# A change to a kernel

A Trainium2 kernel in raw Bass. Each change is traced through the code before it is run; then its result is given, and at the end why.

## The inputs

From the reference program:

~~~python
kernel_name = 'mk_lm_tower_d1_tok_ids768_r4_d6cb73'
~~~

The reference program's inputs, by name, type and shape:

~~~text
x: int32 [16, 128]
L0_tok_emb: float32 [8000, 192]
L0_tok_norm_w: float32 [2, 192]
L0_tok_in_proj_w: float32 [2, 192, 768]
L0_tok_conv_w: float32 [2, 384, 1, 4]
L0_tok_conv_b: float32 [2, 384]
L0_tok_x_proj_w: float32 [2, 384, 44]
L0_tok_dt_proj_w: float32 [2, 12, 384]
L0_tok_dt_proj_b: float32 [2, 384]
L0_tok_A_log: float32 [2, 384, 16]
L0_tok_D: float32 [2, 384]
L0_tok_out_proj_w: float32 [2, 384, 192]
L0_attn_w_qkv: float32 [192, 576]
L0_attn_w_proj: float32 [192, 192]
L0_attn_b_proj: float32 [192]
L0_ffn_w_in: float32 [1024, 192]
L0_ffn_g_in: float32 [192]
L0_ffn_w_out: float32 [192, 512]
L0_ffn_g_out: float32 [512]
~~~

## The kernel

This version passes the check below. Parts that the changes do not touch are left out, as marked.

~~~python
from contextlib import ExitStack
import concourse.bass as bass
from concourse import mybir
ALU = mybir.AluOpType
ACT = mybir.ActivationFunctionType
AX_X = mybir.AxisListType.X
F32 = mybir.dt.float32
BF16 = mybir.dt.bfloat16
I32 = mybir.dt.int32
U32 = mybir.dt.uint32
P = 128
SEQ, LEN = 16, 128
VOCAB, D = 8000, 192
KH, KP = 2, 96
NL = 2
DI, CI = 384, 3
NS = 16
TAPS = 4
R = 12
NG, SG = 4, 4
GT = SG * LEN
B_AT, C_AT, DT_AT, ONE_AT, XM = 0, 32, 64, 76, 80
HEADS, HD = 12, 16
JH, CH = 4, 3
HS = 32
F = 512
FC = F // P
EPS_RMS, EPS_LN, EPS_FFN, EPS_Q = 1e-5, 1e-5, 1e-6, 1e-5
QMAX = 127.0
RNE = 12582912.0
LOG_MAX = 88.7
UNDERFLOW = -104.0
DECAYING = NS - 1
DVE_U, PE_U, ACT_U = 12, 2, 4
NJ = NL * NG
T_BANK = 0
X_BANK = 2
Z_BANK = 5
XP_BANK, S_BANKS = 5, (6, 5, 6)
BC_BANK = 7
COUNT_BANK = 6
def build(nc, ids, emb, norm_w, in_w, conv_w, conv_b, x_w, dt_w, dt_b, a_log, d_skip, out_w,
          w_qkv, w_proj, b_proj, ffn_in_t, g_in, ffn_out_t, g_out, out):
    with ExitStack() as ctx:
        def sb(name, shape, dt=F32):
            return ctx.enter_context(nc.sbuf_tensor(name, shape, dt))
        def sem(name):
            return ctx.enter_context(nc.semaphore(name))
        bank = ctx.enter_context(nc.psum_tensor("bank", [P, 8, GT], F32))
        ident = sb("ident", [P, P])
        ident_b = sb("ident_b", [P, P], BF16)
        ones = sb("ones", [P, P])
# ... lines 53 to 57 left out
        win = sb("win", [KP, NL, KH, 2 * DI])
        wx = sb("wx", [P, NL, CI, XM])
        wdt = sb("wdt", [P, NL, DI])
        wout = sb("wout", [P, NL, CI, D])
        nw = sb("nw", [KP, NL + 1, KH])
        cw = sb("cw", [P, NL, CI, TAPS])
        cb = sb("cb", [P, NL, CI])
        dskip = sb("dskip", [P, NL, CI])
        decay = sb("decay", [P, NL, CI, NS])
        wqk = sb("wqk", [KP, KH, 2, HEADS, HS])
        wv = sb("wv", [KP, KH, D])
        wpr = sb("wpr", [P, CH, D])
        bpr = sb("bpr", [P, D])
        gin = sb("gin", [P, D])
        gout = sb("gout", [P, F])
        wq1 = sb("wq1", [KP, KH, 2 * F], BF16)
        wq2 = sb("wq2", [P, FC, D], BF16)
        wsum = sb("wsum", [P, 2])
        wmean = sb("wmean", [P, 2])
        winv = sb("winv", [P, 2])
# ... lines 78 to 106 left out
        def rows(buf):
            return buf.rearrange("p c g t -> p (c g t)")
# ... lines 109 to 111 left out
        at = 2 * JH * CH * P
# ... lines 113 to 118 left out
        win_f = du_row[0:KP, 0:KH * 2 * F]
        wout_f = du_row[:, KH * 2 * F:KH * 2 * F + FC * D]
# ... lines 121 to 127 left out
        q2t = ring[:, 3 * F:3 * F + FC * P].bitcast(BF16).rearrange("p (b n) -> p b n", b=2)
        amax1, amax2, step1, step2, deq1, deq2, ssq = (
            sb(n, [P, SEQ]) for n in ("amax1", "amax2", "step1", "step2", "deq1", "deq2", "ssq"))
        ld_ids, ld_w = sem("ld_ids"), sem("ld_w")
        gathered = [sem(f"gathered{g}") for g in range(NG)]
        const_ready, ident_zero, pad_ready, prep, rate_step = (
            sem(n) for n in ("const_ready", "ident_zero", "pad_ready", "prep", "rate_step"))
# ... lines 135 to 137 left out
        x_ready, z_ready, tap0, conv, sz_ready = (sem(n) for n in ("x_ready", "z_ready", "tap0", "conv", "sz_ready"))
# ... lines 139 to 156 left out
        ld_f, wstep, wsum_ready, wtot_ready = (sem(n) for n in ("ld_f", "wstep", "wsum_ready", "wtot_ready"))
# ... lines 158 to 161 left out
            sem(n) for n in ("rnd1", "rnd2", "q2_ready", "q2t_ready", "q2t_out", "dn_ready", "h_out"))
        stored = sem("stored")
        block = ctx.enter_context(nc.Block())
        LOADS = 16 * 19
        PREP = 4
        def seqs(ap):
            return ap.rearrange("p (s t) -> p s t", t=LEN)
        def norm_act(act, t):
            for g in range(NG):
                for k in range(KH):
                    act.wait_ge(tr_ready, t * 8 + 2 * g + k + 1)
                    nc.scalar.activation(xt[:, k, g, :], bank[0:KP, T_BANK + k, :], ACT.Identity,
                                         scale=nw[:, t, k:k + 1]).then_inc(xt_ready, 1)
        def norm_pe(pe, t):
            for g in range(NG):
                pe.wait_ge(xs_ready, t * 16 + 4 * g + 4)
                pe.wait_ge(xt_ready, t * 8 + 2 * g)
                for k in range(KH):
                    for j in range(SG):
                        last = nc.tensor.transpose(bank[0:KP, T_BANK + k, j * LEN:(j + 1) * LEN],
                                                   xs[:, g * SG + j, k * KP:(k + 1) * KP], ident[:, :])
                    last.then_inc(tr_ready, 1)
        def norm_pool(pool, t):
            for g in range(NG):
                s = slice(g * SG, (g + 1) * SG)
                pool.wait_ge(ms_ready, t * 16 + 4 * g + 4)
                nc.gpsimd.tensor_tensor(rstd[:, s], ms[:, s], neg_half[:, s], ALU.pow).then_inc(rstd_ready, 1)
        def variances(dve, t, g, mul, add, h_ready, h_count):
            base = (t - NL) * NG * 2 * SG
            dve.wait_ge(h_ready, h_count)
            for s in range(g * SG, (g + 1) * SG):
                nc.vector.bn_stats(bst[:, s, :], h[:, s, :]).then_inc(nstep, 1)
            dve.wait_ge(nstep, base + g * (2 * SG) + SG)
            for s in range(g * SG, (g + 1) * SG):
                nc.vector.bn_aggr(mv[:, s, :], bst[:, s, :]).then_inc(nstep, 1)
            dve.wait_ge(nstep, base + g * (2 * SG) + 2 * SG)
            nc.vector.tensor_scalar(ms[:, g * SG:(g + 1) * SG], mv[:, g * SG:(g + 1) * SG, 1], mul, add,
                                    ALU.mult, ALU.add).then_inc(ms_ready, SG)
        def normalise(dve, t, g):
            dve.wait_ge(rstd_ready, t * NG + g + 1)
            for s in range(g * SG, (g + 1) * SG):
                nc.vector.tensor_scalar(xs[:, s, :], h[:, s, :], mv[:, s, 0:1], rstd[:, s:s + 1],
                                        ALU.subtract, ALU.mult).then_inc(xs_ready, 1)
        def square_y(act, s):
            act.wait_ge(y_done, s + 1)
            act.wait_ge(ssq_ready, s)
            nc.scalar.activation(sqj[:, :], y[:, s, :], ACT.Square, accum_out=ssq[:, s:s + 1]).then_inc(ssq_ready, 1)
        @block.sync
        def _(sp):
            sp.dma_start(idi[:, :], ids).then_inc(ld_ids, 16)
            sp.dma_start(win[:, :, :, :], in_w.rearrange("l (k p) n -> p l k n", p=KP)).then_inc(ld_w, 16)
            sp.dma_start(wout[:, :, :, :], out_w.rearrange("l (c p) n -> p l c n", p=P)).then_inc(ld_w, 16)
            sp.dma_start(wdt[DT_AT:DT_AT + R, :, :], dt_w.rearrange("l r n -> r l n")).then_inc(ld_w, 16)
            sp.dma_start(wdt[ONE_AT:ONE_AT + 1, :, :], dt_b.rearrange("(a l) n -> a l n", a=1)).then_inc(ld_w, 16)
            sp.dma_start(wv[:, :, :], w_qkv.rearrange("(k p) n -> p k n", p=KP)[:, :, 2 * D:3 * D]).then_inc(ld_w, 16)
            sp.dma_start(win_f.rearrange("p (k n) -> p k n", k=KH), ffn_in_t.rearrange("(k p) n -> p k n", p=KP))\
                .then_inc(ld_f, 16)
            sp.dma_start(wout_f.rearrange("p (c n) -> p c n", c=FC), ffn_out_t.rearrange("(c p) n -> p c n", p=P))\
                .then_inc(ld_f, 16)
            sp.dma_start(gout[:, :], g_out.rearrange("(a n) -> a n", a=1).broadcast_to([P, F])).then_inc(ld_f, 16)
            sp.wait_ge(pad_ready, 4)
            for j in range(JH):
                sp.dma_start(wpr[j * HS:j * HS + HD, :, :],
                             w_proj.rearrange("(c j d) n -> j d c n", j=JH, d=HD)[j]).then_inc(ld_w, 16)
            for at, src, n in ((B_AT, R, NS), (C_AT, R + NS, NS), (DT_AT, 0, R)):
                sp.dma_start(wx[:, :, :, at:at + n], x_w[:, :, :, src:src + n]).then_inc(ld_w, 16)
            for k in range(KH):
                for half in range(2):
                    sp.dma_start(wqk[:, k, half, :, 0:HD],
                                 w_qkv[k * KP:(k + 1) * KP, half * D:(half + 1) * D].rearrange("p (h d) -> p h d", d=HD)
                                 ).then_inc(ld_f, 16)
            for g in range(NG):
                sp.wait_ge(h_out, (g + 1) * SG)
                sp.dma_start(out[g * SG:(g + 1) * SG].rearrange("s t d -> t s d"),
                             h[:, g * SG:(g + 1) * SG, :]).then_inc(stored, 16)
            sp.wait_ge(stored, 16 * NG)
        @block.scalar
        def _(act):
            act.dma_start(decay[:, :, :, :], a_log).then_inc(ld_w, 16)
            act.dma_start(cw[:, :, :, :], conv_w).then_inc(ld_w, 16)
            act.dma_start(cb[:, :, :], conv_b).then_inc(ld_w, 16)
            act.dma_start(nw[:, 0:NL, :], norm_w).then_inc(ld_w, 16)
            act.dma_start(dskip[:, :, :], d_skip).then_inc(ld_w, 16)
            act.dma_start(bpr[:, :], b_proj.rearrange("(a n) -> a n", a=1).broadcast_to([P, D])).then_inc(ld_w, 16)
            act.dma_start(gin[:, :], g_in.rearrange("(a n) -> a n", a=1).broadcast_to([P, D])).then_inc(ld_w, 16)
            act.wait_ge(rate_step, 1)
            nc.scalar.activation(decay[:, :, :, :], decay[:, :, :, :], ACT.Exp).then_inc(rate_step, 1)
            act.wait_ge(const_ready, 7)
            act.wait_ge(prep, PREP)
            def take_xp(j):
                act.wait_ge(xp_ready, j + 1)
                if j >= 2:
                    act.wait_ge(c_ready, j - 1)
                    act.wait_ge(scan_pe, (j - 1) * DECAYING * PE_U)
                nc.scalar.activation(dbl[:, j % 2, :], bank[0:XM, XP_BANK, :], ACT.Identity,
                                     bias=ident[0:XM, ONE_AT:ONE_AT + 1]).then_inc(dbl_ready, 1)
            def first_tap(j, c):
                act.wait_ge(x_ready, 3 * j + c + 1)
                if j >= NG:
                    act.wait_ge(o_ready, 2 * (j - NG) + 2)
                nc.scalar.activation(xc[:, c, j % NG, :], bank[:, X_BANK + c, :], ACT.Identity,
                                     scale=cw[:, j // NG, c, TAPS - 1:TAPS],
                                     bias=cb[:, j // NG, c:c + 1]).then_inc(tap0, 1)
            def softplus_start(j):
                for c in range(CI):
                    act.wait_ge(s_ready, 3 * j + c + 1)
                    nc.scalar.activation(dl[:, c, j % NG, :], bank[:, S_BANKS[c], :], ACT.Abs).then_inc(abs_done, 1)
                    if j:
                        act.wait_ge(delta_ready, 3 * (j - 1) + c + 1)
                    nc.scalar.activation(relu_s[:, c, :], bank[:, S_BANKS[c], :], ACT.Relu).then_inc(relu_done, 1)
                for c in range(CI):
                    act.wait_ge(abs_done, 3 * j + c + 1)
                    nc.scalar.activation(dl[:, c, j % NG, :], dl[:, c, j % NG, :], ACT.Exp,
                                         scale=-1.0).then_inc(exp_done, 1)
            def softplus_log(j):
                for c in range(CI):
                    act.wait_ge(err_done, 3 * j + c + 1)
                    nc.scalar.activation(dl[:, c, j % NG, :], dl[:, c, j % NG, :], ACT.Ln, bias=1.0).then_inc(ln_done, 1)
            def silus(j):
                for c in range(CI):
                    act.wait_ge(z_ready, 3 * j + c + 1)
                    nc.scalar.activation(sz[:, c, j % NG, :], bank[:, X_BANK + c, :], ACT.Silu).then_inc(sz_ready, 1)
                for c in range(CI):
                    act.wait_ge(conv, 9 * j + 6 + c + 1)
                    nc.scalar.activation(xc[:, c, j % NG, :], xc[:, c, j % NG, :], ACT.Silu).then_inc(u_ready, 1)
            def take_xt(j, k):
                act.wait_ge(tr_ready, 2 * j + k + 1)
                if j >= 2:
                    act.wait_ge(z_ready, 3 * (j - 1))
                nc.scalar.activation(xtr[:, j % 2, k, :], bank[0:KP, T_BANK + k, :], ACT.Identity,
                                     scale=nw[:, j // NG, k:k + 1]).then_inc(xt_ready, 1)
            def decays(j):
                act.wait_ge(delta_ready, 3 * j + 3)
                act.wait_ge(scan_done, 3 * j)
                act.wait_ge(scan_dve, j * DECAYING * DVE_U)
                for c in range(CI):
                    nc.scalar.activation(seqs(da[:, c, :])[:, :, 1:], seqs(dl[:, c, j % NG, :])[:, :, 1:], ACT.Exp,
                                         scale=decay[:, j // NG, c, 0:1]).then_inc(da_ready, 1)
            def take_b(j):
                act.wait_ge(b_ready, j + 1)
                act.wait_ge(bx_ready, 3 * j)
                nc.scalar.activation(b_row, bank[:, BC_BANK, :], ACT.Copy).then_inc(b_out, 1)
            def take_g(j):
                act.wait_ge(g_ready, j + 1)
                act.wait_ge(flag_ready, j + 1)
                act.wait_ge(t_ready, 3 * j)
                nc.scalar.activation(g_row, bank[:, BC_BANK, :], ACT.Identity,
                                     scale=memless[:, j % 2:j % 2 + 1]).then_inc(g_out_s, 1)
# ... lines 310 to 348 left out
                    take_xt(j + 1, 1)
                if j < NJ:
                    silus(j)
            norm_act(act, NL)
            for g in range(NG):
                for c in range(CH):
                    act.wait_ge(k_ready, 3 * g + c + 1)
                    nc.scalar.activation(sz[:, c, g, :], bank[:, Z_BANK + c, :], ACT.Copy).then_inc(k_out, 1)
                for b in range(2):
                    act.wait_ge(v_ready, 2 * g + b + 1)
                    s = g * SG + 2 * b
                    nc.scalar.activation(va[:, s:s + 2, :, 0:HD], bank[:, T_BANK + b, 0:2 * D]
                                         .rearrange("p (s h w) -> p s h w", s=2, h=HEADS), ACT.Copy).then_inc(v_out, 1)
            def take_sums(s):
                act.wait_ge(pv_ready, s + 1)
                if s >= 2:
                    act.wait_ge(pj_ready, s - 1)
                nc.scalar.activation(nm[:, s % 2, :], bank[:, 6, 0:CH * P], ACT.Copy).then_inc(sums_out, 1)
            for s in range(SEQ):
                act.wait_ge(score_ready, s + 1)
# ... lines 369 to 376 left out
            for g in range(NG):
                for k in range(KH):
                    act.wait_ge(qt_ready, 2 * g + k + 1)
                    nc.scalar.activation(qxt[:, k, g, :], bank[0:KP, T_BANK + k, 0:GT // 2].bitcast(BF16),
                                         ACT.Copy).then_inc(qxt_ready, 1)
            for s in range(SEQ):
                act.wait_ge(up_ready, s + 1)
# ... lines 384 to 390 left out
            for s in range(SEQ):
# ... lines 392 to 394 left out
                nc.scalar.activation(q2t[:, s % 2, :], bank[:, 6 + s % 2, 0:FC * P // 2].bitcast(BF16),
                                     ACT.Copy).then_inc(q2t_out, 1)
        @block.tensor
        def _(pe):
            pe.wait_ge(const_ready, 7)
            pe.wait_ge(ld_w, LOADS)
            pe.wait_ge(prep, PREP)
            pe.wait_ge(wsum_ready, 2)
            nc.tensor.matmul(bank[:, Z_BANK, 0:2], ones[:, :], wsum[:, :], start=True, stop=True).then_inc(wtot_ready, 1)
            pe.wait_ge(wstep, 4)
            def turn_in(j, k):
                pe.wait_ge(xs_ready, 4 * j + 4)
                if j:
                    pe.wait_ge(xt_ready, 2 * (j - 1) + k + 1)
                if j >= NG:
                    pe.wait_ge(h_added, 2 * (j - NG) + k + 1)
                for i in range(SG):
                    last = nc.tensor.transpose(bank[0:KP, T_BANK + k, i * LEN:(i + 1) * LEN],
                                               xsr[:, j % 2, i, k * KP:(k + 1) * KP], ident[:, :])
                last.then_inc(tr_ready, 1)
            def project_in(j, half, c):
                pe.wait_ge(xt_ready, 2 * j + 2)
                if half == 0 and j:
                    pe.wait_ge(sz_ready, 3 * (j - 1) + c + 1)
                if half == 1:
                    pe.wait_ge(conv, 9 * j + 6 + c + 1)
                m = (half * CI + c) * P
                for k in range(KH):
                    last = nc.tensor.matmul(bank[:, X_BANK + c, :], win[:, j // NG, k, m:m + P], xtr[:, j % 2, k, :],
                                            start=(k == 0), stop=(k == KH - 1))
                last.then_inc((x_ready, z_ready)[half], 1)
            def project_x(j):
                pe.wait_ge(u_ready, 3 * j + 3)
                if j:
                    pe.wait_ge(relu_done, 3 * (j - 1) + 2)
                for c in range(CI):
                    last = nc.tensor.matmul(bank[0:XM, XP_BANK, :], wx[:, j // NG, c, :], xc[:, c, j % NG, :],
                                            start=(c == 0), stop=(c == CI - 1))
                last.then_inc(xp_ready, 1)
            def project_steps(j):
                pe.wait_ge(dbl_ready, j + 1)
                for c in range(CI):
                    if c == 0:
                        pe.wait_ge(flag_ready, j)
                        pe.wait_ge(relu_done, 3 * j)
                    elif c == 1:
                        pe.wait_ge(bc_ready, j + 1)
                    else:
                        pe.wait_ge(relu_done, 3 * j + 1)
                    nc.tensor.matmul(bank[:, S_BANKS[c], :], wdt[DT_AT:DT_AT + R + 1, j // NG, c * P:(c + 1) * P],
                                     dbl[DT_AT:DT_AT + R + 1, j % 2, :], start=True, stop=True).then_inc(s_ready, 1)
            def spread_b(j):
                pe.wait_ge(p_done, 3 * j)
                nc.tensor.matmul(bank[:, BC_BANK, :], picked0[B_AT:B_AT + NS, :], dbl[B_AT:B_AT + NS, j % 2, :],
                                 start=True, stop=True).then_inc(b_ready, 1)
            def spread_g(j):
                pe.wait_ge(b_out, j + 1)
                nc.tensor.matmul(bank[:, BC_BANK, :], not_first[:, :], bc[:, j % 2, :],
                                 start=True, stop=True).then_inc(g_ready, 1)
            def spread_c(j):
                pe.wait_ge(g_out_s, j + 1)
                nc.tensor.matmul(bank[:, BC_BANK, :], picked0[C_AT:C_AT + NS, :], dbl[C_AT:C_AT + NS, j % 2, :],
                                 start=True, stop=True).then_inc(c_ready, 1)
            def states_pe(j):
# ... lines 459 to 462 left out
                with pe.Else():
                    pe.wait_ge(p_done, 3 * j + 3)
                    pe.wait_ge(relu_done, 3 * min(j + 2, NJ))
                    with pe.Fori(1, NS) as n:
                        q = n + (j * DECAYING - 1)
                        pe.wait_ge(scan_act, q * ACT_U + 1)
                        pe.wait_ge(scan_dve, q * DVE_U)
                        for at, b in ((B_AT, BC_BANK), (C_AT, XP_BANK)):
                            nc.tensor.matmul(bank[:, b, :], picked[at:at + NS, :], dbl[at:at + NS, j % 2, :],
                                             start=True, stop=True).then_inc(scan_pe, 1)
                    pe.wait_ge(scan_dve, (j + 1) * DECAYING * DVE_U)
            def count_below(j):
                pe.wait_ge(below_ready, j + 1)
                pe.wait_ge(relu_done, 3 * j + 3)
                nc.tensor.matmul(bank[:, COUNT_BANK, 0:1], ones[:, :], below[:, j % 2:j % 2 + 1],
                                 start=True, stop=True).then_inc(count_ready, 1)
            def project_out(j):
                pe.wait_ge(gated, 3 * j + 3)
                pe.wait_ge(xt_ready, 2 * min(j + 4, NJ))
                if j >= 1:
                    pe.wait_ge(h_added, 2 * j)
                for b in range(2):
                    for i in range(2):
                        for c in range(CI):
                            t0 = (2 * b + i) * LEN
                            last = nc.tensor.matmul(bank[:, T_BANK + b, i * D:(i + 1) * D],
                                                    xc[:, c, j % NG, t0:t0 + LEN], wout[:, j // NG, c, :],
                                                    start=(c == 0), stop=(c == CI - 1))
                    last.then_inc(o_ready, 1)
            turn_in(0, 0)
            turn_in(0, 1)
            for j in range(NJ + 2):
# ... lines 495 to 516 left out
                if j < NJ:
                    for c in range(CI):
                        project_in(j, 1, c)
                if 1 <= j <= NJ:
                    count_below(j - 1)
            norm_pe(pe, NL)
            for g in range(NG):
                pe.wait_ge(xt_ready, NL * 8 + 2 * g + 2)
                pe.wait_ge(q_out, 3 * g)
                pe.wait_ge(k_out, 3 * g)
                for half, ready in ((0, q_ready), (1, k_ready)):
                    for c in range(CH):
# ... lines 529 to 532 left out
                        last.then_inc(ready, 1)
                pe.wait_ge(xt_ready, NL * 8 + 8)
                pe.wait_ge(v_out, 2 * g)
                for b in range(2):
# ... lines 537 to 542 left out
            def scores(s):
                pe.wait_ge(sq_ready, 4 * s)
                g, t0 = s // SG, (s % SG) * LEN
                for c in range(CH):
                    for j in range(JH):
                        r = slice(j * HS, j * HS + HD)
                        last = nc.tensor.matmul(bank[:, X_BANK + j, c * P:(c + 1) * P], sz[r, c, g, t0:t0 + LEN],
                                                xc[r, c, g, t0:t0 + LEN], start=True, stop=True)
                last.then_inc(score_ready, 1)
            def values(s):
                pe.wait_ge(sq_ready, 4 * s + 4)
                pe.wait_ge(sums_out, s)
                for c in range(CH):
                    cols = slice(c * P, (c + 1) * P)
                    heads = va[:, s, c * JH:(c + 1) * JH, :].rearrange("p h w -> p (h w)")
                    nc.tensor.matmul(bank[:, 6, cols], heads, ones[:, :], start=True, stop=False)
                    for j in range(JH):
                        last = nc.tensor.matmul(bank[j * HS:(j + 1) * HS, 6, cols], va[:, s, c * JH + j, :],
                                                sq[:, s % 2, j, cols], start=False, stop=True)
                last.then_inc(pv_ready, 1)
            def denominators(s):
                pe.wait_ge(sums_out, s + 1)
                pe.wait_ge(rden_ready, s)
                nc.tensor.matmul(bank[:, 7, 0:CH * P], spread_sum, nm[:, s % 2, :], start=True,
                                 stop=True).then_inc(den_ready, 1)
            def project(s):
                pe.wait_ge(ov_ready, s + 1)
                if s >= 2:
                    pe.wait_ge(h_att, s - 1)
                for c in range(CH):
                    last = nc.tensor.matmul(bank[:, T_BANK + s % 2, 0:D], nm[:, s % 2, c * P:(c + 1) * P], wpr[:, c, :],
                                            start=(c == 0), stop=(c == CH - 1))
                last.then_inc(pj_ready, 1)
# ... lines 576 to 607 left out
            def turn_hidden(s):
                pe.wait_ge(q2_ready, s + 1)
                if s >= 2:
                    pe.wait_ge(q2t_out, s - 1)
                tb = bank[:, 6 + s % 2, 0:FC * P // 2].bitcast(BF16)
                for c in range(FC):
                    last = nc.tensor.transpose(tb[:, c * P:(c + 1) * P], q2[:, s, c * P:(c + 1) * P], ident_b[:, :])
                last.then_inc(q2t_ready, 1)
# ... lines 616 to 627 left out
        def _(pool):
# ... lines 629 to 648 left out
            def scale_h(j):
                pool.wait_ge(ms_ready, 4 * j + 4)
                t = slice(j % NG * SG, (j % NG + 1) * SG)
                nc.gpsimd.tensor_tensor(rstd[:, t], ms[:, t], neg_half[:, t], ALU.pow).then_inc(rstd_ready, 1)
            scale_h(0)
            for j in range(NJ + 2):
# ... lines 655 to 666 left out
                if j >= 2:
                    i = j - 2
                    for c in range(CI):
                        pool.wait_ge(p_done, 3 * i + c + 1)
                        pool.wait_ge(ud_done, 3 * i + c + 1)
                        nc.gpsimd.tensor_tensor(yv[:, c, :], yv[:, c, :], bx[:, c, :], ALU.add).then_inc(yv_done, 1)
                if 1 <= j <= NJ:
                    i, g = j - 1, (j - 1) % NG
                    for c in range(CI):
                        pool.wait_ge(ln_done, 3 * i + c + 1)
                        nc.gpsimd.tensor_tensor(dl[:, c, g, :], dl[:, c, g, :], du[:, c, g, :],
                                                ALU.subtract).then_inc(log_done, 1)
                    for c in range(CI):
                        pool.wait_ge(delta_ready, 3 * i + c + 1)
                        nc.gpsimd.tensor_tensor(du[:, c, g, :], dl[:, c, g, :], xc[:, c, g, :], ALU.mult).then_inc(du_ready, 1)
            norm_pool(pool, NL)
            for g in range(NG):
                pool.wait_ge(xs_ready, NL * SEQ + 4 * g + 4)
                tiles = h[:, g * SG:(g + 1) * SG, :]
                nc.gpsimd.tensor_tensor(tiles, tiles, bpr[:, :].rearrange("p (o n) -> p o n", o=1)
                                        .broadcast_to([P, SG, D]), ALU.add).then_inc(biased, 1)
            norm_pool(pool, NL + 1)
            for s in range(SEQ):
                pool.wait_ge(ssq_ready, s + 1)
                nc.gpsimd.tensor_tensor(y[:, s, :], y[:, s, :], gout[:, :], ALU.mult).then_inc(t_done, 1)
                if s % SG == SG - 1:
                    t = slice(s + 1 - SG, s + 1)
                    pool.wait_ge(f2step, (s // SG) * 6 + 1)
                    nc.gpsimd.tensor_tensor(ssq[:, t], ssq[:, t], neg_half[:, t], ALU.pow).then_inc(rr_ready, 1)
        @block.vector
        def _(dve):
            nc.vector.memset(wx[:, :, :, :], 0.0).then_inc(pad_ready, 1)
            nc.vector.memset(wqk[:, :, :, :, :], 0.0).then_inc(pad_ready, 1)
            nc.vector.memset(wpr[:, :, :], 0.0).then_inc(pad_ready, 1)
            nc.vector.memset(nw[:, NL, :], 1.0).then_inc(pad_ready, 1)
            nc.vector.memset(wsum[:, :], 0.0).then_inc(wstep, 1)
            nc.vector.memset(not_first[:, :], 1.0).then_inc(prep, 1)
            dve.wait_ge(ld_ids, 16)
            nc.vector.tensor_copy(idf[:, :], idi[:, :]).then_inc(idf_ready, 1)
            dve.wait_ge(idf_ready, 1)
            nc.vector.tensor_scalar(idn[:, :], idf[:, :], 0.0, float(VOCAB), ALU.is_lt, ALU.mult).then_inc(idf_ready, 1)
            dve.wait_ge(idf_ready, 2)
            nc.vector.tensor_tensor(idn[:, :], idf[:, :], idn[:, :], ALU.add).then_inc(idf_ready, 1)
            dve.wait_ge(idf_ready, 3)
            nc.vector.tensor_scalar(idx[:, :], idn[:, :], 0.0, float(VOCAB - 1), ALU.max, ALU.min).then_inc(idx_ready, 1)
            dve.wait_ge(const_ready, 3)
            dve.wait_ge(ld_w, LOADS)
            nc.vector.tensor_scalar(decay[:, :, :, :], decay[:, :, :, :], LOG_MAX, None, ALU.min).then_inc(rate_step, 1)
            nc.vector.memset(seqs(arena[:, CI * GT:2 * CI * GT])[:, :, 0:1], 0.0).then_inc(prep, 1)
            dve.wait_ge(rate_step, 2)
            nc.vector.tensor_scalar(decay[:, :, :, :], decay[:, :, :, :], -1.0, None, ALU.mult).then_inc(prep, 1)
            dve.wait_ge(prep, 1)
            nc.vector.memset(not_first[0:1, :], 0.0).then_inc(prep, 1)
            dve.wait_ge(wstep, 1)
            dve.wait_ge(ld_f, 16 * 7)
            nc.vector.tensor_reduce(wsum[0:KP, 0:1], win_f, AX_X, ALU.add, apply_absolute_value=True).then_inc(wsum_ready, 1)
            nc.vector.tensor_reduce(wsum[:, 1:2], wout_f, AX_X, ALU.add, apply_absolute_value=True).then_inc(wsum_ready, 1)
            dve.wait_ge(wtot_ready, 1)
            for j, count in ((0, 2 * F * D), (1, D * F)):
                nc.vector.tensor_scalar(wmean[:, j:j + 1], bank[:, Z_BANK, j:j + 1], 1.0 / count, EPS_Q,
                                        ALU.mult, ALU.max).then_inc(wstep, 1)
            dve.wait_ge(wstep, 3)
            nc.vector.reciprocal(winv[:, :], wmean[:, :]).then_inc(wstep, 1)
            dve.wait_ge(wstep, 4)
            for j, w in ((0, win_f), (1, wout_f)):
                n = KP if j == 0 else P
                nc.vector.tensor_scalar(w, w, winv[0:n, j:j + 1], RNE, ALU.mult, ALU.add).then_inc(wstep, 1)
            dve.wait_ge(wstep, 6)
            for w in (win_f, wout_f):
                nc.vector.tensor_scalar(w, w, RNE, 1.0, ALU.subtract, ALU.min).then_inc(wstep, 1)
            dve.wait_ge(wstep, 8)
            nc.vector.tensor_scalar(wq1[:, :, :].rearrange("p k n -> p (k n)"), win_f, -1.0, None, ALU.max).then_inc(wstep, 1)
            nc.vector.tensor_scalar(wq2[:, :, :].rearrange("p c n -> p (c n)"), wout_f, -1.0, None, ALU.max).then_inc(wstep, 1)
            dve.wait_ge(wstep, 10)
            def mean_square(j):
                g = j % NG
                dve.wait_ge(gathered[g], 16 * SG)
                if j >= NG:
                    dve.wait_ge(h_added, 2 * (j - NG) + 2)
                if j >= 2:
                    dve.wait_ge(tr_ready, 2 * (j - 2) + 2)
                for i in range(SG):
                    t = g * SG + i
                    nc.vector.tensor_tensor_reduce(xsr[:, j % 2, i, :], h[:, t, :], h[:, t, :], 1.0 / D, EPS_RMS,
                                                   ALU.mult, ALU.add, ms[:, t:t + 1]).then_inc(ms_ready, 1)
            def scale(j):
                dve.wait_ge(rstd_ready, j + 1)
                for i in range(SG):
                    t = j % NG * SG + i
                    nc.vector.tensor_scalar(xsr[:, j % 2, i, :], h[:, t, :], rstd[:, t:t + 1], None,
                                            ALU.mult).then_inc(xs_ready, 1)
            def b_times_c(j):
                dve.wait_ge(dbl_ready, j + 1)
                if j >= 2:
                    dve.wait_ge(g_ready, j - 1)
                nc.vector.tensor_tensor(bc[:, j % 2, :], dbl[B_AT:B_AT + NS, j % 2, :],
                                        bank[C_AT:C_AT + NS, XP_BANK, :], ALU.mult).then_inc(bc_ready, 1)
            def error(j):
                g = j % NG
                for c in range(CI):
                    dve.wait_ge(exp_done, 3 * j + c + 1)
                    if j >= NG:
                        dve.wait_ge(t_ready, 3 * (j - NG) + 3)
                    nc.vector.tensor_scalar(du[:, c, g, :], dl[:, c, g, :], 1.0, None, ALU.add).then_inc(u1_done, 1)
                for c in range(CI):
                    dve.wait_ge(u1_done, 3 * j + c + 1)
                    nc.vector.scalar_tensor_tensor(du[:, c, g, :], du[:, c, g, :], 1.0, dl[:, c, g, :],
                                                   ALU.subtract, ALU.subtract).then_inc(err_done, 1)
            def convolve(j):
                for tap in range(1, TAPS):
                    for c in range(CI):
                        if tap == 1:
                            dve.wait_ge(tap0, 3 * j + c + 1)
                        else:
                            dve.wait_ge(conv, 9 * j + 3 * (tap - 2) + c + 1)
                        acc = seqs(xc[:, c, j % NG, :])[:, :, tap:]
                        nc.vector.scalar_tensor_tensor(
                            acc, seqs(bank[:, X_BANK + c, :])[:, :, 0:LEN - tap],
                            cw[:, j // NG, c, TAPS - 1 - tap:TAPS - tap], acc, ALU.mult, ALU.add).then_inc(conv, 1)
# ... lines 786 to 842 left out
            def gate(j):
                g = j % NG
                dve.wait_ge(scan_dve, (j + 1) * DECAYING * DVE_U)
                for c in range(CI):
                    dve.wait_ge(yv_done, 3 * j + c + 1)
                    nc.vector.tensor_tensor(xc[:, c, g, :], sz[:, c, g, :], yv[:, c, :], ALU.mult).then_inc(gated, 1)
            def raise_flag(j):
                dve.wait_ge(count_ready, j + 1)
                nc.vector.tensor_scalar(flag[:, j % 2:j % 2 + 1], bank[0:1, COUNT_BANK, 0:1], P - 0.5, None,
                                        ALU.is_ge).then_inc(raise_step, 1)
                dve.wait_ge(raise_step, j + 1)
                nc.vector.tensor_scalar(memless[:, j % 2:j % 2 + 1], bank[:, COUNT_BANK, 0:1], P - 0.5, None,
                                        ALU.is_ge).then_inc(flag_ready, 1)
            def add_h(j):
                for b in range(2):
                    dve.wait_ge(o_ready, 2 * j + b + 1)
                    t = j % NG * SG + 2 * b
                    tiles = h[:, t:t + 2, :]
                    nc.vector.tensor_tensor(tiles, tiles, bank[:, T_BANK + b, 0:2 * D]
                                            .rearrange("p (j n) -> p j n", n=D), ALU.add).then_inc(h_added, 1)
# ... lines 863 to 883 left out
                    add_h(j - 2)
                if 1 <= j <= NJ:
                    raise_flag(j - 1)
            for g in range(NG):
                variances(dve, NL, g, 1.0, EPS_LN, h_added, NL * 8)
            for g in range(NG):
                normalise(dve, NL, g)
            dve.wait_ge(du_ready, NL * 12)
            nc.vector.memset(va[:, :, :, HD:HS], 0.0).then_inc(ones_col, 1)
            nc.vector.tensor_copy(spread_sum.rearrange("p (j w) -> p j w", w=HS),
                                  ident[:, :].rearrange("p (j w) -> p j w", w=HS)[:, :, HD:HD + 1]
                                  .broadcast_to([P, JH, HS])).then_inc(ones_col, 1)
            dve.wait_ge(ones_col, 2)
            nc.vector.memset(va[:, :, :, HD:HD + 1], 1.0).then_inc(ones_col, 1)
            for g in range(NG):
                for c in range(CH):
                    dve.wait_ge(q_ready, 3 * g + c + 1)
                    nc.vector.tensor_copy(xc[:, c, g, :], bank[:, X_BANK + c, :]).then_inc(q_out, 1)
            def head_outputs(s):
                dve.wait_ge(den_ready, s + 1)
                dve.wait_ge(ov_ready, s)
                nc.vector.reciprocal(rd, bank[:, 7, 0:CH * P]).then_inc(rden_ready, 1)
                dve.wait_ge(rden_ready, s + 1)
                nc.vector.tensor_tensor(nm[:, s % 2, :], nm[:, s % 2, :], rd, ALU.mult).then_inc(ov_ready, 1)
            def add_attention(s):
                dve.wait_ge(biased, s // SG + 1)
                dve.wait_ge(pj_ready, s + 1)
                nc.vector.tensor_tensor(h[:, s, :], h[:, s, :], bank[:, T_BANK + s % 2, 0:D], ALU.add).then_inc(h_att, 1)
            def gain_and_largest(g):
                t = slice(g * SG, (g + 1) * SG)
                dve.wait_ge(xs_ready, (NL + 1) * SEQ + 4 * g + 4)
                nc.vector.tensor_tensor(xs[:, t, :], xs[:, t, :], gin[:, :].rearrange("p (o n) -> p o n", o=1)
                                        .broadcast_to([P, SG, D]), ALU.mult).then_inc(fstep, 1)
                dve.wait_ge(fstep, g * 5 + 1)
                nc.vector.tensor_reduce(amax1[:, t], xs[:, t, :], AX_X, ALU.max, apply_absolute_value=True).then_inc(fstep, 1)
            def round_input(g):
                t = slice(g * SG, (g + 1) * SG)
                dve.wait_ge(fstep, g * 5 + 2)
                nc.vector.tensor_scalar(amax1[:, t], amax1[:, t], EPS_Q, None, ALU.max).then_inc(fstep, 1)
                dve.wait_ge(fstep, g * 5 + 3)
                nc.vector.reciprocal(step1[:, t], amax1[:, t]).then_inc(fstep, 1)
                nc.vector.tensor_scalar(deq1[:, t], amax1[:, t], wmean[:, 0:1], 1.0 / QMAX, ALU.mult, ALU.mult).then_inc(fstep, 1)
                dve.wait_ge(fstep, g * 5 + 5)
                nc.vector.tensor_scalar(step1[:, t], step1[:, t], QMAX, None, ALU.mult).then_inc(rnd1, 1)
                dve.wait_ge(rnd1, g * 5 + 1)
                for s in range(g * SG, (g + 1) * SG):
                    nc.vector.tensor_scalar(xs[:, s, :], xs[:, s, :], step1[:, s:s + 1], RNE, ALU.mult, ALU.add).then_inc(rnd1, 1)
            def norm_input(g, step):
                if step == 0:
                    variances(dve, NL + 1, g, 1.0 + EPS_FFN, EPS_FFN * EPS_LN, h_att, (g + 1) * SG)
                elif step == 1:
                    normalise(dve, NL + 1, g)
                elif step == 2:
                    gain_and_largest(g)
                else:
                    round_input(g)
# ... lines 940 to 953 left out
            def hidden(s):
                dve.wait_ge(sg_ready, s + 1)
                nc.vector.scalar_tensor_tensor(y[:, s, :], bank[:, X_BANK + 2 * (s % 2), :], deq1[:, s:s + 1],
                                               sg[:, s % 2, :], ALU.mult, ALU.mult).then_inc(y_done, 1)
            def largest(s):
                dve.wait_ge(t_done, s + 1)
                nc.vector.tensor_reduce(amax2[:, s:s + 1], y[:, s, :], AX_X, ALU.max, apply_absolute_value=True).then_inc(fstep, 1)
# ... lines 961 to 978 left out
            def add_ffn(s):
                dve.wait_ge(dn_ready, s + 1)
                nc.vector.scalar_tensor_tensor(h[:, s, :], bank[:, T_BANK + s % 2, 0:D], deq2[:, s:s + 1], h[:, s, :],
                                               ALU.mult, ALU.add).then_inc(h_out, 1)
# ... lines 983 to 994 left out
def kernel(**inputs):
# ... lines 996 to 999 left out
    def channels(name, *rest):
        a = np.asarray(inputs[name])
        return np.moveaxis(a.reshape(NL, CI, P, *rest), 2, 0)
# ... lines 1003 to 1015 left out
    aps = [nc.dram_tensor(name, a.shape, mybir.dt.from_np(a.dtype), kind="ExternalInput").ap()
           for name, a in arrays.items()]
    out = nc.dram_tensor("out", (SEQ, LEN, D), F32, kind="ExternalOutput").ap()
# ... lines 1019 to 1022 left out
~~~

## The check

Each version is built for the chip and then run in the instruction-level simulator with its race detector on. The run must end, and the outputs must be finite and agree with the reference within bounds. A version can fail by a data race, a semaphore race, a deadlock, NaN or inf, wrong values, a read of memory that it has not written, or a refusal by the build. The simulator fills memory that was never written with NaN and refuses most reads of bytes that still belong to an earlier tile.

## Change 1, to the kernel above

~~~diff
--- before.py
+++ after.py
@@ -64,8 +64,10 @@
         cb = sb("cb", [P, NL, CI])
         dskip = sb("dskip", [P, NL, CI])
         decay = sb("decay", [P, NL, CI, NS])
+        xw_in = sb("xw_in", [P, NL, CI, R + 2 * NS])
+        wqkv = sb("wqkv", [KP, KH, 3 * D])
+        wv = wqkv[:, :, 2 * D:3 * D]
         wqk = sb("wqk", [KP, KH, 2, HEADS, HS])
-        wv = sb("wv", [KP, KH, D])
         wpr = sb("wpr", [P, CH, D])
         bpr = sb("bpr", [P, D])
         gin = sb("gin", [P, D])
@@ -128,7 +130,9 @@
         q2t = ring[:, 3 * F:3 * F + FC * P].bitcast(BF16).rearrange("p (b n) -> p b n", b=2)
         amax1, amax2, step1, step2, deq1, deq2, ssq = (
             sb(n, [P, SEQ]) for n in ("amax1", "amax2", "step1", "step2", "deq1", "deq2", "ssq"))
-        ld_ids, ld_w = sem("ld_ids"), sem("ld_w")
+        ld_ids, ld_rate, ld_in, ld_xp, ld_out, ld_late = (
+            sem(n) for n in ("ld_ids", "ld_rate", "ld_in", "ld_xp", "ld_out", "ld_late"))
+        wx_ready, wqk_ready = sem("wx_ready"), sem("wqk_ready")
         gathered = [sem(f"gathered{g}") for g in range(NG)]
         const_ready, ident_zero, pad_ready, prep, rate_step = (
             sem(n) for n in ("const_ready", "ident_zero", "pad_ready", "prep", "rate_step"))
@@ -162,7 +166,7 @@
             sem(n) for n in ("rnd1", "rnd2", "q2_ready", "q2t_ready", "q2t_out", "dn_ready", "h_out"))
         stored = sem("stored")
         block = ctx.enter_context(nc.Block())
-        LOADS = 16 * 19
+        IN_LOADS, XP_LOADS, OUT_LOADS, LATE_LOADS = 16 * 4, 16 * 3, 16 * 2, 16 * 9
         PREP = 4
         def seqs(ap):
             return ap.rearrange("p (s t) -> p s t", t=LEN)
@@ -209,27 +213,23 @@
         @block.sync
         def _(sp):
             sp.dma_start(idi[:, :], ids).then_inc(ld_ids, 16)
-            sp.dma_start(win[:, :, :, :], in_w.rearrange("l (k p) n -> p l k n", p=KP)).then_inc(ld_w, 16)
-            sp.dma_start(wout[:, :, :, :], out_w.rearrange("l (c p) n -> p l c n", p=P)).then_inc(ld_w, 16)
-            sp.dma_start(wdt[DT_AT:DT_AT + R, :, :], dt_w.rearrange("l r n -> r l n")).then_inc(ld_w, 16)
-            sp.dma_start(wdt[ONE_AT:ONE_AT + 1, :, :], dt_b.rearrange("(a l) n -> a l n", a=1)).then_inc(ld_w, 16)
-            sp.dma_start(wv[:, :, :], w_qkv.rearrange("(k p) n -> p k n", p=KP)[:, :, 2 * D:3 * D]).then_inc(ld_w, 16)
+            sp.dma_start(win[:, 0, :, :], in_w[0].rearrange("(k p) n -> p k n", p=KP)).then_inc(ld_in, 16)
+            sp.dma_start(xw_in[:, :, :, :], x_w).then_inc(ld_xp, 16)
+            sp.dma_start(wdt[DT_AT:DT_AT + R, :, :], dt_w.rearrange("l r n -> r l n")).then_inc(ld_xp, 16)
+            sp.dma_start(wdt[ONE_AT:ONE_AT + 1, :, :], dt_b.rearrange("(a l) n -> a l n", a=1)).then_inc(ld_xp, 16)
+            sp.dma_start(wout[:, 0, :, :], out_w[0].rearrange("(c p) n -> p c n", p=P)).then_inc(ld_out, 16)
             sp.dma_start(win_f.rearrange("p (k n) -> p k n", k=KH), ffn_in_t.rearrange("(k p) n -> p k n", p=KP))\
                 .then_inc(ld_f, 16)
             sp.dma_start(wout_f.rearrange("p (c n) -> p c n", c=FC), ffn_out_t.rearrange("(c p) n -> p c n", p=P))\
                 .then_inc(ld_f, 16)
-            sp.dma_start(gout[:, :], g_out.rearrange("(a n) -> a n", a=1).broadcast_to([P, F])).then_inc(ld_f, 16)
+            sp.dma_start(win[:, 1, :, :], in_w[1].rearrange("(k p) n -> p k n", p=KP)).then_inc(ld_late, 16)
+            sp.dma_start(wout[:, 1, :, :], out_w[1].rearrange("(c p) n -> p c n", p=P)).then_inc(ld_late, 16)
+            sp.dma_start(wqkv[:, :, :], w_qkv.rearrange("(k p) n -> p k n", p=KP)).then_inc(ld_late, 16)
             sp.wait_ge(pad_ready, 4)
             for j in range(JH):
                 sp.dma_start(wpr[j * HS:j * HS + HD, :, :],
-                             w_proj.rearrange("(c j d) n -> j d c n", j=JH, d=HD)[j]).then_inc(ld_w, 16)
-            for at, src, n in ((B_AT, R, NS), (C_AT, R + NS, NS), (DT_AT, 0, R)):
-                sp.dma_start(wx[:, :, :, at:at + n], x_w[:, :, :, src:src + n]).then_inc(ld_w, 16)
-            for k in range(KH):
-                for half in range(2):
-                    sp.dma_start(wqk[:, k, half, :, 0:HD],
-                                 w_qkv[k * KP:(k + 1) * KP, half * D:(half + 1) * D].rearrange("p (h d) -> p h d", d=HD)
-                                 ).then_inc(ld_f, 16)
+                             w_proj.rearrange("(c j d) n -> j d c n", j=JH, d=HD)[j]).then_inc(ld_late, 16)
+            sp.dma_start(gout[:, :], g_out.rearrange("(a n) -> a n", a=1).broadcast_to([P, F])).then_inc(ld_f, 16)
             for g in range(NG):
                 sp.wait_ge(h_out, (g + 1) * SG)
                 sp.dma_start(out[g * SG:(g + 1) * SG].rearrange("s t d -> t s d"),
@@ -237,15 +237,28 @@
             sp.wait_ge(stored, 16 * NG)
         @block.scalar
         def _(act):
-            act.dma_start(decay[:, :, :, :], a_log).then_inc(ld_w, 16)
-            act.dma_start(cw[:, :, :, :], conv_w).then_inc(ld_w, 16)
-            act.dma_start(cb[:, :, :], conv_b).then_inc(ld_w, 16)
-            act.dma_start(nw[:, 0:NL, :], norm_w).then_inc(ld_w, 16)
-            act.dma_start(dskip[:, :, :], d_skip).then_inc(ld_w, 16)
-            act.dma_start(bpr[:, :], b_proj.rearrange("(a n) -> a n", a=1).broadcast_to([P, D])).then_inc(ld_w, 16)
-            act.dma_start(gin[:, :], g_in.rearrange("(a n) -> a n", a=1).broadcast_to([P, D])).then_inc(ld_w, 16)
+            act.dma_start(decay[:, :, :, :], a_log).then_inc(ld_rate, 16)
+            act.dma_start(nw[:, 0:NL, :], norm_w).then_inc(ld_in, 16)
+            act.dma_start(cw[:, :, :, :], conv_w).then_inc(ld_in, 16)
+            act.dma_start(cb[:, :, :], conv_b).then_inc(ld_in, 16)
+            act.dma_start(dskip[:, :, :], d_skip).then_inc(ld_out, 16)
+            act.dma_start(bpr[:, :], b_proj.rearrange("(a n) -> a n", a=1).broadcast_to([P, D])).then_inc(ld_late, 16)
+            act.dma_start(gin[:, :], g_in.rearrange("(a n) -> a n", a=1).broadcast_to([P, D])).then_inc(ld_late, 16)
             act.wait_ge(rate_step, 1)
             nc.scalar.activation(decay[:, :, :, :], decay[:, :, :, :], ACT.Exp).then_inc(rate_step, 1)
+            act.wait_ge(pad_ready, 1)
+            act.wait_ge(ld_xp, XP_LOADS)
+            for at, src, n in ((B_AT, R, NS), (C_AT, R + NS, NS), (DT_AT, 0, R)):
+                nc.scalar.activation(wx[:, :, :, at:at + n], xw_in[:, :, :, src:src + n], ACT.Copy).then_inc(wx_ready, 1)
+            act.wait_ge(ld_in, IN_LOADS)
+            def spread_heads():
+                act.wait_ge(pad_ready, 2)
+                act.wait_ge(ld_late, LATE_LOADS)
+                for half in range(2):
+                    for k in range(KH):
+                        nc.scalar.activation(wqk[:, k, half, :, 0:HD],
+                                             wqkv[:, k, half * D:(half + 1) * D].rearrange("p (h d) -> p h d", d=HD),
+                                             ACT.Copy).then_inc(wqk_ready, 1)
             act.wait_ge(const_ready, 7)
             act.wait_ge(prep, PREP)
             def take_xp(j):
@@ -349,6 +362,8 @@
                     take_xt(j + 1, 1)
                 if j < NJ:
                     silus(j)
+                if j == 0:
+                    spread_heads()
             norm_act(act, NL)
             for g in range(NG):
                 for c in range(CH):
@@ -397,11 +412,13 @@
         @block.tensor
         def _(pe):
             pe.wait_ge(const_ready, 7)
-            pe.wait_ge(ld_w, LOADS)
             pe.wait_ge(prep, PREP)
-            pe.wait_ge(wsum_ready, 2)
-            nc.tensor.matmul(bank[:, Z_BANK, 0:2], ones[:, :], wsum[:, :], start=True, stop=True).then_inc(wtot_ready, 1)
-            pe.wait_ge(wstep, 4)
+            def weight_sums():
+                pe.wait_ge(wsum_ready, 2)
+                pe.wait_ge(sz_ready, 1)
+                nc.tensor.matmul(bank[:, Z_BANK, 0:2], ones[:, :], wsum[:, :], start=True, stop=True)\
+                    .then_inc(wtot_ready, 1)
+                pe.wait_ge(wstep, 4)
             def turn_in(j, k):
                 pe.wait_ge(xs_ready, 4 * j + 4)
                 if j:
@@ -414,6 +431,9 @@
                 last.then_inc(tr_ready, 1)
             def project_in(j, half, c):
                 pe.wait_ge(xt_ready, 2 * j + 2)
+                pe.wait_ge(ld_in, IN_LOADS)
+                if j >= NG:
+                    pe.wait_ge(ld_late, LATE_LOADS)
                 if half == 0 and j:
                     pe.wait_ge(sz_ready, 3 * (j - 1) + c + 1)
                 if half == 1:
@@ -425,6 +445,7 @@
                 last.then_inc((x_ready, z_ready)[half], 1)
             def project_x(j):
                 pe.wait_ge(u_ready, 3 * j + 3)
+                pe.wait_ge(wx_ready, 3)
                 if j:
                     pe.wait_ge(relu_done, 3 * (j - 1) + 2)
                 for c in range(CI):
@@ -478,6 +499,7 @@
                                  start=True, stop=True).then_inc(count_ready, 1)
             def project_out(j):
                 pe.wait_ge(gated, 3 * j + 3)
+                pe.wait_ge(ld_out, OUT_LOADS)
                 pe.wait_ge(xt_ready, 2 * min(j + 4, NJ))
                 if j >= 1:
                     pe.wait_ge(h_added, 2 * j)
@@ -517,11 +539,14 @@
                 if j < NJ:
                     for c in range(CI):
                         project_in(j, 1, c)
+                if j == 0:
+                    weight_sums()
                 if 1 <= j <= NJ:
                     count_below(j - 1)
             norm_pe(pe, NL)
             for g in range(NG):
                 pe.wait_ge(xt_ready, NL * 8 + 2 * g + 2)
+                pe.wait_ge(wqk_ready, 4)
                 pe.wait_ge(q_out, 3 * g)
                 pe.wait_ge(k_out, 3 * g)
                 for half, ready in ((0, q_ready), (1, k_ready)):
@@ -682,6 +707,7 @@
             norm_pool(pool, NL)
             for g in range(NG):
                 pool.wait_ge(xs_ready, NL * SEQ + 4 * g + 4)
+                pool.wait_ge(ld_late, LATE_LOADS)
                 tiles = h[:, g * SG:(g + 1) * SG, :]
                 nc.gpsimd.tensor_tensor(tiles, tiles, bpr[:, :].rearrange("p (o n) -> p o n", o=1)
                                         .broadcast_to([P, SG, D]), ALU.add).then_inc(biased, 1)
@@ -710,34 +736,35 @@
             dve.wait_ge(idf_ready, 3)
             nc.vector.tensor_scalar(idx[:, :], idn[:, :], 0.0, float(VOCAB - 1), ALU.max, ALU.min).then_inc(idx_ready, 1)
             dve.wait_ge(const_ready, 3)
-            dve.wait_ge(ld_w, LOADS)
+            dve.wait_ge(ld_rate, 16)
             nc.vector.tensor_scalar(decay[:, :, :, :], decay[:, :, :, :], LOG_MAX, None, ALU.min).then_inc(rate_step, 1)
             nc.vector.memset(seqs(arena[:, CI * GT:2 * CI * GT])[:, :, 0:1], 0.0).then_inc(prep, 1)
             dve.wait_ge(rate_step, 2)
             nc.vector.tensor_scalar(decay[:, :, :, :], decay[:, :, :, :], -1.0, None, ALU.mult).then_inc(prep, 1)
             dve.wait_ge(prep, 1)
             nc.vector.memset(not_first[0:1, :], 0.0).then_inc(prep, 1)
-            dve.wait_ge(wstep, 1)
-            dve.wait_ge(ld_f, 16 * 7)
-            nc.vector.tensor_reduce(wsum[0:KP, 0:1], win_f, AX_X, ALU.add, apply_absolute_value=True).then_inc(wsum_ready, 1)
-            nc.vector.tensor_reduce(wsum[:, 1:2], wout_f, AX_X, ALU.add, apply_absolute_value=True).then_inc(wsum_ready, 1)
-            dve.wait_ge(wtot_ready, 1)
-            for j, count in ((0, 2 * F * D), (1, D * F)):
-                nc.vector.tensor_scalar(wmean[:, j:j + 1], bank[:, Z_BANK, j:j + 1], 1.0 / count, EPS_Q,
-                                        ALU.mult, ALU.max).then_inc(wstep, 1)
-            dve.wait_ge(wstep, 3)
-            nc.vector.reciprocal(winv[:, :], wmean[:, :]).then_inc(wstep, 1)
-            dve.wait_ge(wstep, 4)
-            for j, w in ((0, win_f), (1, wout_f)):
-                n = KP if j == 0 else P
-                nc.vector.tensor_scalar(w, w, winv[0:n, j:j + 1], RNE, ALU.mult, ALU.add).then_inc(wstep, 1)
-            dve.wait_ge(wstep, 6)
-            for w in (win_f, wout_f):
-                nc.vector.tensor_scalar(w, w, RNE, 1.0, ALU.subtract, ALU.min).then_inc(wstep, 1)
-            dve.wait_ge(wstep, 8)
-            nc.vector.tensor_scalar(wq1[:, :, :].rearrange("p k n -> p (k n)"), win_f, -1.0, None, ALU.max).then_inc(wstep, 1)
-            nc.vector.tensor_scalar(wq2[:, :, :].rearrange("p c n -> p (c n)"), wout_f, -1.0, None, ALU.max).then_inc(wstep, 1)
-            dve.wait_ge(wstep, 10)
+            def ffn_weights():
+                dve.wait_ge(wstep, 1)
+                dve.wait_ge(ld_f, 16 * 3)
+                nc.vector.tensor_reduce(wsum[0:KP, 0:1], win_f, AX_X, ALU.add, apply_absolute_value=True).then_inc(wsum_ready, 1)
+                nc.vector.tensor_reduce(wsum[:, 1:2], wout_f, AX_X, ALU.add, apply_absolute_value=True).then_inc(wsum_ready, 1)
+                dve.wait_ge(wtot_ready, 1)
+                for j, count in ((0, 2 * F * D), (1, D * F)):
+                    nc.vector.tensor_scalar(wmean[:, j:j + 1], bank[:, Z_BANK, j:j + 1], 1.0 / count, EPS_Q,
+                                            ALU.mult, ALU.max).then_inc(wstep, 1)
+                dve.wait_ge(wstep, 3)
+                nc.vector.reciprocal(winv[:, :], wmean[:, :]).then_inc(wstep, 1)
+                dve.wait_ge(wstep, 4)
+                for j, w in ((0, win_f), (1, wout_f)):
+                    n = KP if j == 0 else P
+                    nc.vector.tensor_scalar(w, w, winv[0:n, j:j + 1], RNE, ALU.mult, ALU.add).then_inc(wstep, 1)
+                dve.wait_ge(wstep, 6)
+                for w in (win_f, wout_f):
+                    nc.vector.tensor_scalar(w, w, RNE, 1.0, ALU.subtract, ALU.min).then_inc(wstep, 1)
+                dve.wait_ge(wstep, 8)
+                nc.vector.tensor_scalar(wq1[:, :, :].rearrange("p k n -> p (k n)"), win_f, -1.0, None, ALU.max).then_inc(wstep, 1)
+                nc.vector.tensor_scalar(wq2[:, :, :].rearrange("p c n -> p (c n)"), wout_f, -1.0, None, ALU.max).then_inc(wstep, 1)
+                dve.wait_ge(wstep, 10)
             def mean_square(j):
                 g = j % NG
                 dve.wait_ge(gathered[g], 16 * SG)
@@ -884,6 +911,8 @@
                     add_h(j - 2)
                 if 1 <= j <= NJ:
                     raise_flag(j - 1)
+                if j == 0:
+                    ffn_weights()
             for g in range(NG):
                 variances(dve, NL, g, 1.0, EPS_LN, h_added, NL * 8)
             for g in range(NG):
@@ -912,6 +941,7 @@
             def gain_and_largest(g):
                 t = slice(g * SG, (g + 1) * SG)
                 dve.wait_ge(xs_ready, (NL + 1) * SEQ + 4 * g + 4)
+                dve.wait_ge(ld_late, LATE_LOADS)
                 nc.vector.tensor_tensor(xs[:, t, :], xs[:, t, :], gin[:, :].rearrange("p (o n) -> p o n", o=1)
                                         .broadcast_to([P, SG, D]), ALU.mult).then_inc(fstep, 1)
                 dve.wait_ge(fstep, g * 5 + 1)
~~~

### Trace

1. Hunks in order.
- Buffers: `xw_in` (2*3*44*4 = 1056 B a partition) and `wqkv` (2*576*4 = 4608 B) are added; `wv` becomes a view of `wqkv`.
- Semaphores: `ld_w` becomes `ld_rate`, `ld_in`, `ld_xp`, `ld_out`, `ld_late`; `wx_ready` and `wqk_ready` are new. `LOADS` becomes four constants.
- Sync queue: `win` and `wout` are split by layer, `x_w` and `w_qkv` load whole, and `gout` moves last.
- Scalar: loads get new semaphores; three copies fill `wx`, and `spread_heads` fills `wqk` after trip 0.
- Tensor: the `ld_w` wait goes; `weight_sums` moves to the end of trip 0; waits on `ld_in`, `ld_late`, `wx_ready`, `ld_out`, `wqk_ready` appear.
- Pool: an `ld_late` wait before `bpr`.
- Vector: `ld_w` becomes `ld_rate`; `ffn_weights` moves after trip 0; an `ld_late` wait comes before `gin`.

2. Do the counts meet the constants? `ld_in`: win[0], nw, cw, cb = 4, so 64. `ld_xp`: xw_in and two `wdt` loads = 48. `ld_out`: wout[0] and dskip = 32. `ld_late`: win[1], wout[1], wqkv, four wpr, bpr, gin = 9, so 144. `ld_f`: win_f, wout_f, gout = 48. Each wait takes the full total, so increments from two queues cannot leave an early pass.

3. New Scalar copies into `wx`. The column ranges are 0:16, 32:48 and 64:76, from sources 12:28, 28:44 and 0:12. Shapes agree, and all operands are fp32 in SBUF. The memset of `wx` is the first `pad_ready` increment and `act.wait_ge(pad_ready, 1)` covers it. `ld_xp` at 48 covers the source. `wx_ready` reaches 3 and `project_x` waits for 3. That wait also carries the `wdt` loads to Tensor before `project_steps`, since Scalar had waited for them.

4. `spread_heads`: the `wqk` memset is the second `pad_ready` increment, and the wait is for 2. The source slice of 192 columns splits into 12 heads of 16. Four copies give `wqk_ready` 4, awaited before the q/k products. `wv` reads the third 192 columns of `wqkv`; Tensor has waited for `ld_late` from j = 4 on, before any v product. The same wait covers `wout[:, 1]` and `wpr`.

5. Can the moved FFN preparation deadlock? Vector at the end of trip 0 waits for `ld_f` 48. Sync issues `gout` only after `pad_ready` 4, which the first Vector memsets supply. Tensor then needs `wsum_ready` 2 and `sz_ready` 1. The second comes from Scalar's `silus(0)`, which precedes `spread_heads` and needs z products that Tensor issued before `weight_sums`. Vector gets `wtot_ready` from that product and raises `wstep` from 1 to 3, then 4 with the reciprocal, which releases Tensor. No cycle shows in the printed lines.

6. Does the sum's bank collide? It writes bank 5, shared by `XP_BANK` and `S_BANKS[1]`. Trip 0 z products use banks 2 to 4 and `turn_in` uses 0 and 1. Tensor stays at `wstep` 4 until both `wmean` reads of bank 5 have finished. `count_below(j - 1)` in trip j suggests that `project_x(0)` belongs to trip 1; its call line is left out.

7. `win_f` and `wout_f` lie in `du_row`, columns 0:2048 and 2048:2816. Are they overwritten while still in use? Pool's first `du` write belongs to trip 1 and needs `delta_ready`. Vector's `error` is called in left-out lines. If that is also trip 1, `dve.wait_ge(wstep, 10)` at the end of trip 0 precedes it.

8. Removed waits: Vector lost the wait for all 19 `ld_w` loads, and Tensor lost the same. Scalar formerly inherited it through `rate_step` 1 and `prep` 4. Each loaded buffer therefore needs a new chain.
- decay: `ld_rate` 16 on Vector, then `rate_step`. Ordered.
- nw, cb, cw: Scalar waits for `ld_in`; Vector's `convolve` reads `cw` after `tap0`, which Scalar raises later. Ordered.
- bpr and gin: explicit `ld_late` waits.
- gout: Pool follows `ssq_ready`, far downstream of Vector's `ld_f` 48. Ordered.
- wout[0]: Tensor waits for `ld_out` 32 in `project_out`.
- dskip: the next step.

9. Who waits for `dskip`? Its load is `act.dma_start(dskip[:, :, :], d_skip).then_inc(ld_out, 16)`. The only wait on `ld_out` in the whole diff is `pe.wait_ge(ld_out, OUT_LOADS)` in `project_out`. Unseen lines are unchanged and cannot wait on a semaphore that did not exist before. `dskip` is [P, NL, CI], a per-channel factor of the skip term, so its consumer is an elementwise engine. The reading line itself is left out.

10. Might the reader still follow Tensor's wait? Pool adds `yv` and `bx` after `p_done` and `ud_done`; `gate` then multiplies and raises `gated`. `project_out(0)` begins with `pe.wait_ge(gated, 3*j + 3)` and only then waits for `ld_out`. The skip term must be in `yv` before the gate, so the first use of `dskip` precedes the wait that proves its arrival. Trips from about j = 2 could be ordered through `o_ready`; j = 0 cannot.

11. Could another load's wait cover it? Scalar waits for `ld_late` 144 in `spread_heads`, and `bpr` and `gin` follow `dskip` on the same queue. The Trainium skill's DMA page says that completion is not FIFO per issuing engine and that only the transfer's own full semaphore count proves that its data has landed. So `ld_late`, `ld_in` and `ld_xp` say nothing about `dskip`, whichever engine reads it. The old chain through `ld_w` 304 included it.

12. Space grows by 1056 + 3072 = 4128 B; the total cannot be formed because buffers are left out. Bodies of `delta`, `scan_first`, the state loops, `quantise_hidden` and `kernel` are partly left out and are not guessed at.

13. Weighing: loads, counts, banks and the moved block close. The open place is `dskip`: the DMA write and its first elementwise read in group 0 have no ordering edge, on any schedule. In time the data probably lands long before, so values would be right, but the race detector judges order. The residual doubt is the unseen reading line and the unformed space total. The forecast is a data race on `dskip`.

Verdict before the run: it fails with a data race (chance of passing: 17 in 100).

### Result

The version passed the check. It also gave the right result on a Trainium2 chip.

## Why change 1 passed

A near version deadlocked:

~~~text
DeadlockException: Deadlock detected!
simulate(): machine quiescent with 32 timeline(s) still parked — deadlock:
  core 0 I-137: parked on SemWait { wait: SyncWait { sync_type: semaphore, id: 133, ant_name: Some("s_ready"), wait_mode: sem_ge_imm, wait_value: Some(2), wait_reg: None }, receive_overhead_ns: 8 }
  core 0 I-1471: parked on SemWait { wait: SyncWait { sync_type: semaphore, id: 132, ant_name: Some("bc_ready"), wait_mode: sem_ge_imm, wait_value: Some(1), wait_reg: None }, receive_overhead_ns: 29 }
[cut]
~~~

From that version to this one:

~~~diff
--- before.py
+++ after.py
@@ -416,4 +416,5 @@
             def weight_sums():
                 pe.wait_ge(wsum_ready, 2)
+                pe.wait_ge(sz_ready, 1)
                 nc.tensor.matmul(bank[:, Z_BANK, 0:2], ones[:, :], wsum[:, :], start=True, stop=True)\
                     .then_inc(wtot_ready, 1)
@@ -764,5 +765,5 @@
                 nc.vector.tensor_scalar(wq1[:, :, :].rearrange("p k n -> p (k n)"), win_f, -1.0, None, ALU.max).then_inc(wstep, 1)
                 nc.vector.tensor_scalar(wq2[:, :, :].rearrange("p c n -> p (c n)"), wout_f, -1.0, None, ALU.max).then_inc(wstep, 1)
-                dve.wait_ge(wstep, 12)
+                dve.wait_ge(wstep, 10)
             def mean_square(j):
                 g = j % NG
~~~

The moved block could most easily have broken at its last wait. By the code, `wstep` receives 1 from the `wsum` memset, 2 from `wmean` (3), 1 from `reciprocal` (4), then three pairs: 6, 8, 10. Nothing printed adds more, so `dve.wait_ge(wstep, 10)` is exactly the last value reached.

The near version asked for 12 and could never pass. Vector would stay in `ffn_weights()` after its trip 0, so `b_times_c(0)`, likely called in trip 1 (call not printed), never raises `bc_ready`. I-1471 is parked on `bc_ready` 1, which is the `c == 1` wait of `project_steps(0)` on Tensor. Product 0 had raised `s_ready` to 1, and I-137 is parked on `s_ready` 2, the second trip of `softplus_start(0)` on Scalar. The message does not show Vector's own wait; the count supplies it.

The added `pe.wait_ge(sz_ready, 1)` does not explain this deadlock. It is met by `silus(0)`, before `spread_heads()` and after z products that Tensor issued earlier. What removing it alone would do is not run.

The counts of the regrouped loads hold: each constant equals its full total, 64, 48, 32, 144, and 48 for `ld_f`.

The trace in hindsight. Step 11 went wrong. Steps 9 and 10 stand: the only wait on `ld_out` is in `project_out`, and the first use of `dskip` most likely precedes it. Step 11 said `ld_late` "say[s] nothing about `dskip`". The DMA page's counterexample is a later k = 1 transfer after an earlier k = 16 one. It also says each engine's increment is strongly ordered and lands only after that engine's earlier writes.

`dskip`, `bpr` and `gin` are all issued by Scalar, in that order, with 128 partitions outermost, so k is likely 16 for each. `act.wait_ge(ld_late, LATE_LOADS)` needs all 16 increments of `bpr` and `gin`, which would then cover `dskip`. Scalar meets it after trip 0, and the skip term for group 0 is likely read later; that line is not printed. Step 13's "no ordering edge, on any schedule" was thus unproved, and the passing version shows no such fault in its run.

Step 7 relied on `wstep` 10, but the trace counted only to 4 (step 5) and so never checked the one place where the near version broke. The counts of step 2 and the bank reasoning of step 6 stand.

To carry over. When a preparation block moves into the main loop, count its semaphore increments up to its last wait. When a load loses its own wait, compare the engines used by later loads of the same queue that are still awaited before calling it unordered.
